# Start-up of the tower kernel: six half-height weight stages, constant loads moved to the sync queue, new table row order, new first-chunk timetable for the hot tables

A Trainium2 kernel in raw Bass, reviewed for correctness before it was run.

## The reference

~~~python
import numpy as np
import jax
import jax.numpy as jnp
def _softmax(x, axis=-1):
    return jax.nn.softmax(x, axis=axis)
def _gelu(x):
    return jax.nn.gelu(x, approximate=True)
def _silu(x):
    return jax.nn.silu(x)
def _sigmoid(x):
    return jax.nn.sigmoid(x)
def _layernorm(x, axis=-1, eps=1e-05):
    m = jnp.mean(x, axis=axis, keepdims=True)
    v = jnp.var(x, axis=axis, keepdims=True)
    return (x - m) / jnp.sqrt(v + eps)
def _scatter_add(tgt, idx, src, axis=0):
    return tgt.at[idx].add(src)
def _segment_sum(src, seg, n):
    return jax.ops.segment_sum(src, seg, n)
kernel_name = 'mk_dlrm_tower_d1_rec_r8_9e22c7'
def setup_inputs(seed: int=0):
    np.random.seed(seed)
    _w = jnp.asarray
    def _rec_inputs():
        import jax
        import jax.numpy as jnp
        _tk = jax.random.key(seed)
        dense_ctx = jax.random.normal(jax.random.fold_in(_tk, 190), (2048, 16), jnp.float32)
        ids = jnp.stack([jax.random.randint(jax.random.fold_in(_tk, 200 + f), (2048,), 0, v, jnp.int32) for f, v in enumerate([1250, 1250, 12500, 1250, 1250, 12500, 1000, 12500, 1250, 12500, 1250, 125000, 12500, 125000, 1250, 12500, 125000, 125000, 12500, 125000, 1250, 1250, 12500, 1000, 12500, 125000, 1000, 12500, 1250, 12500, 1000, 1250, 1000, 12500, 1000, 1000, 1250, 12500, 1250, 1000])], axis=1)
        tbl_0 = 0.05 * jax.random.normal(jax.random.fold_in(_tk, 500 + 0), (1250, 32), jnp.float32)
        tbl_1 = 0.05 * jax.random.normal(jax.random.fold_in(_tk, 500 + 1), (1250, 32), jnp.float32)
        tbl_2 = 0.05 * jax.random.normal(jax.random.fold_in(_tk, 500 + 2), (12500, 32), jnp.float32)
        tbl_3 = 0.05 * jax.random.normal(jax.random.fold_in(_tk, 500 + 3), (1250, 32), jnp.float32)
        tbl_4 = 0.05 * jax.random.normal(jax.random.fold_in(_tk, 500 + 4), (1250, 32), jnp.float32)
        tbl_5 = 0.05 * jax.random.normal(jax.random.fold_in(_tk, 500 + 5), (12500, 32), jnp.float32)
        tbl_6 = 0.05 * jax.random.normal(jax.random.fold_in(_tk, 500 + 6), (1000, 32), jnp.float32)
        tbl_7 = 0.05 * jax.random.normal(jax.random.fold_in(_tk, 500 + 7), (12500, 32), jnp.float32)
        tbl_8 = 0.05 * jax.random.normal(jax.random.fold_in(_tk, 500 + 8), (1250, 32), jnp.float32)
        tbl_9 = 0.05 * jax.random.normal(jax.random.fold_in(_tk, 500 + 9), (12500, 32), jnp.float32)
        tbl_10 = 0.05 * jax.random.normal(jax.random.fold_in(_tk, 500 + 10), (1250, 32), jnp.float32)
        tbl_11 = 0.05 * jax.random.normal(jax.random.fold_in(_tk, 500 + 11), (125000, 32), jnp.float32)
        tbl_12 = 0.05 * jax.random.normal(jax.random.fold_in(_tk, 500 + 12), (12500, 32), jnp.float32)
        tbl_13 = 0.05 * jax.random.normal(jax.random.fold_in(_tk, 500 + 13), (125000, 32), jnp.float32)
        tbl_14 = 0.05 * jax.random.normal(jax.random.fold_in(_tk, 500 + 14), (1250, 32), jnp.float32)
        tbl_15 = 0.05 * jax.random.normal(jax.random.fold_in(_tk, 500 + 15), (12500, 32), jnp.float32)
        tbl_16 = 0.05 * jax.random.normal(jax.random.fold_in(_tk, 500 + 16), (125000, 32), jnp.float32)
        tbl_17 = 0.05 * jax.random.normal(jax.random.fold_in(_tk, 500 + 17), (125000, 32), jnp.float32)
        tbl_18 = 0.05 * jax.random.normal(jax.random.fold_in(_tk, 500 + 18), (12500, 32), jnp.float32)
        tbl_19 = 0.05 * jax.random.normal(jax.random.fold_in(_tk, 500 + 19), (125000, 32), jnp.float32)
        tbl_20 = 0.05 * jax.random.normal(jax.random.fold_in(_tk, 500 + 20), (1250, 32), jnp.float32)
        tbl_21 = 0.05 * jax.random.normal(jax.random.fold_in(_tk, 500 + 21), (1250, 32), jnp.float32)
        tbl_22 = 0.05 * jax.random.normal(jax.random.fold_in(_tk, 500 + 22), (12500, 32), jnp.float32)
        tbl_23 = 0.05 * jax.random.normal(jax.random.fold_in(_tk, 500 + 23), (1000, 32), jnp.float32)
        tbl_24 = 0.05 * jax.random.normal(jax.random.fold_in(_tk, 500 + 24), (12500, 32), jnp.float32)
        tbl_25 = 0.05 * jax.random.normal(jax.random.fold_in(_tk, 500 + 25), (125000, 32), jnp.float32)
        tbl_26 = 0.05 * jax.random.normal(jax.random.fold_in(_tk, 500 + 26), (1000, 32), jnp.float32)
        tbl_27 = 0.05 * jax.random.normal(jax.random.fold_in(_tk, 500 + 27), (12500, 32), jnp.float32)
        tbl_28 = 0.05 * jax.random.normal(jax.random.fold_in(_tk, 500 + 28), (1250, 32), jnp.float32)
        tbl_29 = 0.05 * jax.random.normal(jax.random.fold_in(_tk, 500 + 29), (12500, 32), jnp.float32)
        tbl_30 = 0.05 * jax.random.normal(jax.random.fold_in(_tk, 500 + 30), (1000, 32), jnp.float32)
        tbl_31 = 0.05 * jax.random.normal(jax.random.fold_in(_tk, 500 + 31), (1250, 32), jnp.float32)
        tbl_32 = 0.05 * jax.random.normal(jax.random.fold_in(_tk, 500 + 32), (1000, 32), jnp.float32)
        tbl_33 = 0.05 * jax.random.normal(jax.random.fold_in(_tk, 500 + 33), (12500, 32), jnp.float32)
        tbl_34 = 0.05 * jax.random.normal(jax.random.fold_in(_tk, 500 + 34), (1000, 32), jnp.float32)
        tbl_35 = 0.05 * jax.random.normal(jax.random.fold_in(_tk, 500 + 35), (1000, 32), jnp.float32)
        tbl_36 = 0.05 * jax.random.normal(jax.random.fold_in(_tk, 500 + 36), (1250, 32), jnp.float32)
        tbl_37 = 0.05 * jax.random.normal(jax.random.fold_in(_tk, 500 + 37), (12500, 32), jnp.float32)
        tbl_38 = 0.05 * jax.random.normal(jax.random.fold_in(_tk, 500 + 38), (1250, 32), jnp.float32)
        tbl_39 = 0.05 * jax.random.normal(jax.random.fold_in(_tk, 500 + 39), (1000, 32), jnp.float32)
        _rk = jax.random.fold_in(_tk, 7)
        W_top1 = 0.0354441 * jax.random.normal(jax.random.fold_in(_tk, 801), (796, 512), jnp.float32)
        W_top2 = 0.0441942 * jax.random.normal(jax.random.fold_in(_tk, 802), (512, 256), jnp.float32)
        W_top3 = 0.0625 * jax.random.normal(jax.random.fold_in(_tk, 803), (256, 1), jnp.float32)
        b_top1 = jnp.zeros((512,), jnp.float32)
        b_top2 = jnp.zeros((256,), jnp.float32)
        return (dense_ctx, ids, tbl_0, tbl_1, tbl_2, tbl_3, tbl_4, tbl_5, tbl_6, tbl_7, tbl_8, tbl_9, tbl_10, tbl_11, tbl_12, tbl_13, tbl_14, tbl_15, tbl_16, tbl_17, tbl_18, tbl_19, tbl_20, tbl_21, tbl_22, tbl_23, tbl_24, tbl_25, tbl_26, tbl_27, tbl_28, tbl_29, tbl_30, tbl_31, tbl_32, tbl_33, tbl_34, tbl_35, tbl_36, tbl_37, tbl_38, tbl_39, W_top1, b_top1, W_top2, b_top2, W_top3)
    dense_ctx, ids, tbl_0, tbl_1, tbl_2, tbl_3, tbl_4, tbl_5, tbl_6, tbl_7, tbl_8, tbl_9, tbl_10, tbl_11, tbl_12, tbl_13, tbl_14, tbl_15, tbl_16, tbl_17, tbl_18, tbl_19, tbl_20, tbl_21, tbl_22, tbl_23, tbl_24, tbl_25, tbl_26, tbl_27, tbl_28, tbl_29, tbl_30, tbl_31, tbl_32, tbl_33, tbl_34, tbl_35, tbl_36, tbl_37, tbl_38, tbl_39, W_top1, b_top1, W_top2, b_top2, W_top3 = _rec_inputs()
    def _L0_rec_setup():
        import jax, jax.numpy as jnp
        import numpy as np
        NUM_FIELDS = 40
        _I_IDX, _J_IDX = np.triu_indices(NUM_FIELDS, k=1)
        key = jax.random.key(seed)
        k1, k2 = jax.random.split(key)
        batch, num_fields, embed_dim = (1024, NUM_FIELDS, 32)
        num_interactions = num_fields * (num_fields - 1) // 2
        embeddings = jax.random.normal(k1, (batch, num_fields, embed_dim), dtype=jnp.float32)
        W = jax.random.normal(k2, (num_interactions, embed_dim, embed_dim), dtype=jnp.float32)
        return {'embeddings': embeddings, 'W': W}
    _L0_rec_all = _L0_rec_setup()
    _L0_rec_in = {k: v for k, v in _L0_rec_all.items() if k in ('W',)}
    del _L0_rec_all
    return {'dense_ctx': dense_ctx, 'ids': ids, 'tbl_0': tbl_0, 'tbl_1': tbl_1, 'tbl_2': tbl_2, 'tbl_3': tbl_3, 'tbl_4': tbl_4, 'tbl_5': tbl_5, 'tbl_6': tbl_6, 'tbl_7': tbl_7, 'tbl_8': tbl_8, 'tbl_9': tbl_9, 'tbl_10': tbl_10, 'tbl_11': tbl_11, 'tbl_12': tbl_12, 'tbl_13': tbl_13, 'tbl_14': tbl_14, 'tbl_15': tbl_15, 'tbl_16': tbl_16, 'tbl_17': tbl_17, 'tbl_18': tbl_18, 'tbl_19': tbl_19, 'tbl_20': tbl_20, 'tbl_21': tbl_21, 'tbl_22': tbl_22, 'tbl_23': tbl_23, 'tbl_24': tbl_24, 'tbl_25': tbl_25, 'tbl_26': tbl_26, 'tbl_27': tbl_27, 'tbl_28': tbl_28, 'tbl_29': tbl_29, 'tbl_30': tbl_30, 'tbl_31': tbl_31, 'tbl_32': tbl_32, 'tbl_33': tbl_33, 'tbl_34': tbl_34, 'tbl_35': tbl_35, 'tbl_36': tbl_36, 'tbl_37': tbl_37, 'tbl_38': tbl_38, 'tbl_39': tbl_39, 'W_top1': W_top1, 'b_top1': b_top1, 'W_top2': W_top2, 'b_top2': b_top2, 'W_top3': W_top3, 'L0_rec_W': _L0_rec_in['W']}
def reference(dense_ctx, ids, tbl_0, tbl_1, tbl_2, tbl_3, tbl_4, tbl_5, tbl_6, tbl_7, tbl_8, tbl_9, tbl_10, tbl_11, tbl_12, tbl_13, tbl_14, tbl_15, tbl_16, tbl_17, tbl_18, tbl_19, tbl_20, tbl_21, tbl_22, tbl_23, tbl_24, tbl_25, tbl_26, tbl_27, tbl_28, tbl_29, tbl_30, tbl_31, tbl_32, tbl_33, tbl_34, tbl_35, tbl_36, tbl_37, tbl_38, tbl_39, W_top1, b_top1, W_top2, b_top2, W_top3, L0_rec_W):
    import jax
    import jax.numpy as jnp
    def _L0_rec_ref(embeddings, W):
        import jax, jax.numpy as jnp
        import numpy as np
        NUM_FIELDS = 40
        _I_IDX, _J_IDX = np.triu_indices(NUM_FIELDS, k=1)
        vi = embeddings[:, _I_IDX, :]
        vj = embeddings[:, _J_IDX, :]
        return jnp.einsum('bke,kef,bkf->bk', vi, W, vj)
    e = jnp.stack([tbl_0[ids[:, 0]], tbl_1[ids[:, 1]], tbl_2[ids[:, 2]], tbl_3[ids[:, 3]], tbl_4[ids[:, 4]], tbl_5[ids[:, 5]], tbl_6[ids[:, 6]], tbl_7[ids[:, 7]], tbl_8[ids[:, 8]], tbl_9[ids[:, 9]], tbl_10[ids[:, 10]], tbl_11[ids[:, 11]], tbl_12[ids[:, 12]], tbl_13[ids[:, 13]], tbl_14[ids[:, 14]], tbl_15[ids[:, 15]], tbl_16[ids[:, 16]], tbl_17[ids[:, 17]], tbl_18[ids[:, 18]], tbl_19[ids[:, 19]], tbl_20[ids[:, 20]], tbl_21[ids[:, 21]], tbl_22[ids[:, 22]], tbl_23[ids[:, 23]], tbl_24[ids[:, 24]], tbl_25[ids[:, 25]], tbl_26[ids[:, 26]], tbl_27[ids[:, 27]], tbl_28[ids[:, 28]], tbl_29[ids[:, 29]], tbl_30[ids[:, 30]], tbl_31[ids[:, 31]], tbl_32[ids[:, 32]], tbl_33[ids[:, 33]], tbl_34[ids[:, 34]], tbl_35[ids[:, 35]], tbl_36[ids[:, 36]], tbl_37[ids[:, 37]], tbl_38[ids[:, 38]], tbl_39[ids[:, 39]]], axis=1)
    z = _L0_rec_ref(e, L0_rec_W)
    z = z.reshape(z.shape[0], -1)
    h = jnp.concatenate([z, dense_ctx], axis=1)
    h = jnp.maximum(h @ W_top1 + b_top1, 0.0)
    h = jnp.maximum(h @ W_top2 + b_top2, 0.0)
    y = h @ W_top3
    return y
_drawn_inputs = setup_inputs
def setup_inputs(seed=0):
    import zlib
    import numpy as np
    out = dict(_drawn_inputs(seed))
    spreads = {'b_top1': (0.0, 0.1), 'b_top2': (0.0, 0.1)}
    factors = {}
    for name, (base, spread) in spreads.items():
        noise = np.random.default_rng([zlib.crc32(name.encode()), seed]).standard_normal(out[name].shape)
        drawn = base * np.exp(spread * noise) if base else spread * noise
        out[name] = jnp.asarray(drawn.astype(out[name].dtype))
    for name, factor in factors.items():
        out[name] = (out[name] * factor).astype(out[name].dtype)
    return out
~~~

## The kernel before

This version passed the check below.

~~~python
from contextlib import ExitStack
import concourse.bass as bass
from concourse import mybir
F32 = mybir.dt.float32
F32R = mybir.dt.float32r
I32 = mybir.dt.int32
ALU = mybir.AluOpType
ACT = mybir.ActivationFunctionType
P = 128
BATCH, FIELDS, EMB = 2048, 40, 32
DENSE = 16
H1, H2 = 512, 256
TILES = BATCH // P
CHUNK = 2 * P
CHUNKS = BATCH // CHUNK
O1, O2 = H1 // P, H2 // P
BLOCK, SMALL = 16, 8
HOT = (6, 23, 26, 30)
HOTS = len(HOT)
ORDER = [f for f in range(FIELDS) if f not in HOT] + list(HOT)
GATHERED = FIELDS - HOTS
GROUP = 8
GROUPS = 5
A1, A2, B1, B2, S1 = range(GROUPS)
GROUP_SIZE = [GROUP, GROUP, GROUP, GROUP, SMALL - HOTS]
RAWS, ETS = 6, 3
QUARTER = 4
V_A, V_B, V_S, V_ROW = 0, 24, 48, 60
VOCAB, PART = 1000, 125
PARTS = VOCAB // PART
PAIRS = HOTS // 2
HOT_RING = 3
SLOTS = 25
PIECES, A_BANKS = 2 * SLOTS, 3
CLASSES = 7
CLASS_OF = [s // 4 for s in range(24)] + [6]
CLASS_END = [3, 7, 11, 15, 19, 23, 24]
ROWS = [120, 128, 120, 128, 128, 128, 112]
BUF_OF = [0, 1, 0, 1, 0, 1, 2]
OWN, CROSS = (0, 2), (1, 3, 4, 5)
Z_BANKS = 2
def sources_of_slot(s):
    k, at = CLASS_OF[s], s % 4
    if k in OWN:
        base = 0 if k == 0 else BLOCK
        n = 8 if at < 2 else 7
        return [(base + 4 * at + u, 256 * u, [base + (4 * at + u + 1 + i) % BLOCK for i in range(n)]) for u in range(4)]
    if k in CROSS:
        first = {1: BLOCK, 3: BLOCK + GROUP, 4: 2 * BLOCK, 5: 2 * BLOCK}[k] + 2 * at
        base = BLOCK if k == 5 else 0
        return [(first + u, 512 * u, [base + i for i in range(BLOCK)]) for u in range(2)]
    out = []
    for j in range(SMALL):
        n = 4 if j < 4 else 3
        out.append((2 * BLOCK + j, 128 * j if j < 4 else 512 + 96 * (j - 4),
                    [2 * BLOCK + (j + 1 + i) % SMALL for i in range(n)]))
    return out
def k_base(s):
    k, at = CLASS_OF[s], s % 4
    if k in OWN and at > 1:
        return 64 + 28 * (at - 2)
    return 0 if k == 6 else 32 * at
SOURCES = [sources_of_slot(s) for s in range(SLOTS)]
W_WIDTH = [sum(EMB * len(x[2]) for x in SOURCES[s]) for s in range(SLOTS)]
W_AT = [sum(W_WIDTH[:s]) for s in range(SLOTS + 1)]
assert len({frozenset((j, i)) for x in SOURCES for j, _, met in x for i in met}) == FIELDS * (FIELDS - 1) // 2
assert W_AT[SLOTS] == FIELDS * (FIELDS - 1) // 2 * EMB
HI_AT = [-9, -7, -2, 2, 8]
T_AT = [-8, -6, -1, 3, 9]
COPY_AT = [-7, -5, 0, 4, 10]
V_AT = [-5, -4, -1, 3, 11]
V_LAST = [19, 19, 23, 23, 24]
ET_FROM = [0, 2, 4, 10, 16]
ET_LAST = [9 - SLOTS, 15 - SLOTS, 24 - SLOTS, 1, 3]
HOT_AT = [[-23 + 3 * k for k in range(PARTS)], [1 + 2 * k for k in range(PARTS)]]
HOT_FIRST = [-9 + k for k in range(PARTS)]
HOT_COPY_AT = [0, 16]
HOT_FROM = [18, 19]
HOT_V_AT = 18
HOT_V_COPY_AT = [19, SLOTS + 1]
SUM_AT = [[end + 2 + i for i in range(4)] for end in CLASS_END[:6]] + [[29]]
Z_COPY_AT = [9, 13, 17, 21, 25, 29, 30]
R_AT = [[16, 17], [18, 19], [20, 21], [22, 23], [26, 27], [30, 31], [32, 33]]
R_FIRST = [[26, 26], [27, 27], [28, 28], [29, 29], [30, 30], [31, 31], [32, 33]]
R_RELU_AT = 34
T2_AT = [35, 36]
T2_RELU_AT = 37
T3_AT, Y_AT = 38, 39
DENSE_AT = 12
W_AHEAD = 10
STAGE = 3
FIRST = -W_AHEAD - STAGE
END = TILES * SLOTS
LAST = END + Y_AT - SLOTS + 1
def groups_at(n, at):
    return [(t, g) for g in range(GROUPS) for t in [(n - at[g]) // SLOTS]
            if (n - at[g]) % SLOTS == 0 and 0 <= t < TILES]
def tile_at(n, at):
    t, rest = divmod(n - at, SLOTS)
    return t if rest == 0 and 0 <= t < TILES else None
def hot_at(n):
    out = []
    for p in range(PAIRS):
        for k in range(PARTS):
            at = HOT_AT[p][k]
            c, rest = divmod(n - at, 2 * SLOTS)
            if rest == 0 and 0 < c < CHUNKS or c == 0 and rest == 0 and p:
                out.append((c, p, k))
            if p == 0 and n == HOT_FIRST[k]:
                out.append((0, p, k))
    return out
def chunk_at(n, at):
    c, rest = divmod(n - at, 2 * SLOTS)
    return c if rest == 0 and 0 <= c < CHUNKS else None
def sums_at(n):
    out = []
    for k in range(CLASSES):
        count = 8 if k == 6 else EMB
        for i, at in enumerate(SUM_AT[k]):
            if (t := tile_at(n, at)) is not None:
                out.append((t, k, range(count * i // len(SUM_AT[k]), count * (i + 1) // len(SUM_AT[k])), count))
    return out
def rows_gathered(q):
    return 16 * sum(GROUP_SIZE[r % GROUPS] for r in range(q % RAWS, q + 1, RAWS))
HELD_BEFORE = [4 - CLASSES, 5 - CLASSES, 0, 1, 2, 3, 6 - CLASSES]
def build(nc, ids, ids_hot, tables, w, dense, w1, b1, w2, b2, w3, ident, pick, rows, out):
    with ExitStack() as ctx:
        def sb(name, shape, dt=F32):
            return ctx.enter_context(nc.sbuf_tensor(name, shape, dt))
        def psum(name, shape):
            return ctx.enter_context(nc.psum_tensor(name, shape, F32))
        def sem(name):
            return ctx.enter_context(nc.semaphore(name))
        w_sb = sb("w_sb", [P, W_AT[SLOTS]])
        ids_sb = sb("ids_sb", [P, 2, QUARTER, GATHERED], I32)
        raw = sb("raw", [P, RAWS, GROUP, EMB])
        hl = sb("hl", [P, GROUP, 2, EMB])
        et = sb("et", [P, ETS, GROUP, P])
        et_hot = sb("et_hot", [P, HOTS, CHUNK])
        vt = sb("vt", [P, EMB, V_ROW])
        prod = sb("prod", [P, 2, EMB, P])
        prod_s = sb("prod_s", [P, EMB, 28])
        zt = sb("zt", [P, CLASSES, P])
        w1_sb = sb("w1_sb", [P, CLASSES, H1])
        w2_sb = sb("w2_sb", [P, O1, H2])
        w3_sb = sb("w3_sb", [P, O2])
        b1_sb = sb("b1_sb", [P, O1])
        b2_sb = sb("b2_sb", [P, O2])
        h1_sb = sb("h1_sb", [P, O1, P])
        h2_sb = sb("h2_sb", [P, O2, P])
        y_sb = sb("y_sb", [1, P])
        id_sb = sb("id_sb", [P, P])
        pick_sb = sb("pick_sb", [P, EMB])
        table = sb("table", [P, HOTS, PARTS, 2, EMB])
        hot_ids = sb("hot_ids", [P, 2, CHUNK], I32)
        rows_sb = sb("rows_sb", [P, PARTS])
        hot = sb("hot", [P, HOT_RING, 2, CHUNK])
        stage = [w1_sb[:].rearrange("p k o -> p (k o)")[:, 1024 * i:1024 * i + 1024] for i in range(STAGE)]
        table_in = prod[0:PART, 1].rearrange("p e k -> p (e k)")[:, 0:HOTS * PARTS * EMB] \
            .rearrange("p (f k e) -> p f k e", f=HOTS, k=PARTS)
        pick_in = prod[:, 1, EMB - 1, 0:EMB]
        a_ps = psum("a_ps", [P, A_BANKS, 512])
        z_ps = psum("z_ps", [P, Z_BANKS, 512])
        t_ps = psum("t_ps", [P, GROUP // 2, P])
        o_ps = psum("o_ps", [P, 2, CHUNK])
        h_ps = psum("h_ps", [P, O1, P])
        const_in = sem("const_in")
        ids_in = [sem(f"ids_in{i}") for i in range(2)]
        tables_in = sem("tables_in")
        top_in = sem("top_in")
        w_in = [sem(f"w_in{i}") for i in range(STAGE)]
        w_high = sem("w_high")
        w_low = sem("w_low")
        pick_ready = sem("pick_ready")
        table_high = sem("table_high")
        table_low = sem("table_low")
        gathered = [sem(f"gathered{i}") for i in range(RAWS)]
        h_split = sem("h_split")
        l_split = sem("l_split")
        e_transposed = sem("e_transposed")
        e_copied = sem("e_copied")
        et_in = [sem(f"et_in{i}") for i in range(ETS)]
        v_ready = sem("v_ready")
        hot_ids_in = sem("hot_ids_in")
        hot_distance = sem("hot_distance")
        hot_ready = sem("hot_ready")
        hot_read = sem("hot_read")
        hot_copied = sem("hot_copied")
        hot_in = [sem(f"hot_in{p}") for p in range(PAIRS)]
        hot_v_done = sem("hot_v_done")
        hot_v_ready = sem("hot_v_ready")
        a_ready = sem("a_ready")
        multiplied = sem("multiplied")
        z_summed = sem("z_summed")
        z_copied = sem("z_copied")
        z_read = sem("z_read")
        dense_in = sem("dense_in")
        h1_ready = sem("h1_ready")
        top2_done = sem("top2_done")
        h2_ready = sem("h2_ready")
        top3_done = sem("top3_done")
        y_ready = sem("y_ready")
        y_out = sem("y_out")
        block = ctx.enter_context(nc.Block())
        @block.sync
        def _(sp):
            def weights_of(s):
                if s >= STAGE:
                    sp.wait_ge(w_low, s - STAGE + 1)
                for r in range(4):
                    sp.dma_start(stage[s % STAGE][EMB * r:EMB * r + EMB, 0:W_WIDTH[s]],
                                 w[:, W_AT[s]:W_AT[s + 1]]).then_inc(w_in[s % STAGE], 16)
            def ids_of(h):
                if h >= 2:
                    sp.wait_ge(v_ready, GROUPS * QUARTER * (h - 1))
                sp.dma_start(ids_sb[:, h % 2], ids[:, QUARTER * h:QUARTER * h + QUARTER]).then_inc(ids_in[h % 2], 16)
            def hot_ids_of(c, p):
                if 2 * c + p:
                    sp.wait_ge(hot_distance, PARTS * (2 * c + p))
                sp.dma_start(hot_ids[0:PART], ids_hot[2 * p:2 * p + 2, CHUNK * c:CHUNK * c + CHUNK]
                             .unsqueeze(0).broadcast_to([PART, 2, CHUNK])).then_inc(hot_ids_in, 16)
            def sources_of(t, g):
                q, size = GROUPS * t + g, GROUP_SIZE[g]
                n = q % ETS
                sp.wait_ge(e_copied, q + 1)
                sp.dma_start(et[64:128, n, 0:size:2, :], et[0:64, n, 0:size:2, :]).then_inc(et_in[n], 16)
                sp.dma_start(et[0:64, n, 1:size:2, :], et[64:128, n, 1:size:2, :]).then_inc(et_in[n], 16)
            def hot_sources_of(c, p):
                sp.wait_ge(hot_copied, 2 * c + p + 1)
                sp.dma_start(et_hot[64:128, 2 * p:2 * p + 2, :], et_hot[0:64, 2 * p:2 * p + 2, :]).then_inc(hot_in[p], 16)
            def dense_of(t):
                if t:
                    sp.wait_ge(z_read, CLASSES * t)
                sp.dma_start(zt[112:128, CLASSES - 1, :], dense[:, P * t:P * t + P]).then_inc(dense_in, 16)
            def result_of(t):
                sp.wait_ge(y_ready, t + 1)
                sp.dma_start(out[:, P * t:P * t + P], y_sb[:]).then_inc(y_out, 16)
            ids_of(0)
            ids_of(1)
            hot_ids_of(0, 0)
            for n in range(FIRST, LAST):
                if 0 <= n - FIRST < SLOTS:
                    weights_of(n - FIRST)
                if n == SLOTS - W_AHEAD + 1:
                    sp.wait_ge(w_low, SLOTS)
                    sp.dma_start(w1_sb[:], w1).then_inc(top_in, 16)
                    sp.dma_start(w2_sb[:], w2).then_inc(top_in, 16)
                for c, p, k in hot_at(n + 2):
                    if k == PARTS - 1 and 2 * c + p + 1 < 2 * CHUNKS:
                        hot_ids_of(c + p, 1 - p)
                for t, g in groups_at(n, COPY_AT):
                    sources_of(t, g)
                for p in range(PAIRS):
                    if (c := chunk_at(n, HOT_COPY_AT[p])) is not None:
                        hot_sources_of(c, p)
                if (t := tile_at(n, DENSE_AT)) is not None:
                    dense_of(t)
                if (t := tile_at(n, Y_AT)) is not None:
                    result_of(t)
                if (t := tile_at(n, SLOTS - 1)) is not None and t % QUARTER == 0 and 0 < t < TILES - QUARTER:
                    ids_of(t // QUARTER + 1)
            sp.wait_ge(y_out, 16 * TILES)
        @block.gpsimd
        def _(pool):
            for t in range(TILES):
                if t % QUARTER == 0:
                    pool.wait_ge(ids_in[t // QUARTER % 2], 16 * (t // QUARTER // 2 + 1))
                for g in range(GROUPS):
                    q = GROUPS * t + g
                    if q >= RAWS:
                        pool.wait_ge(l_split, q - RAWS + 1)
                        pool.wait_ge(v_ready, q - RAWS + 1)
                    for i in range(GROUP_SIZE[g]):
                        f = GROUP * g + i
                        pool.indirect_dma_start(
                            out=raw[:, q % RAWS, i, :], out_offset=None, in_=tables[f],
                            in_offset=bass.IndirectOffsetOnAxis(
                                ap=ids_sb[:, t // QUARTER % 2, t % QUARTER, f:f + 1], axis=0),
                        ).then_inc(gathered[q % RAWS], 16)
        @block.tensor
        def _(pe):
            mm = nc.tensor.matmul
            def sources(t, g):
                q = GROUPS * t + g
                pe.wait_ge(l_split, q + 1)
                if q:
                    pe.wait_ge(e_copied, q)
                for u in range(GROUP_SIZE[g] // 2):
                    pair = hl[:, 2 * u:2 * u + 2].rearrange("p f s e -> p (f s e)")
                    last = nc.tensor.transpose(t_ps[:, u, :], pair, id_sb[:])
                last.then_inc(e_transposed, 1)
            def hot_sources(c, p, k):
                unit = PARTS * (2 * c + p) + k
                if unit == 0:
                    pe.wait_ge(table_low, 1)
                if k == 0 and p:
                    pe.wait_ge(hot_copied, 2 * c + 1)
                elif k == 0 and c:
                    pe.wait_ge(hot_v_ready, 2 * c)
                pe.wait_ge(hot_ready, unit + 1)
                for i in range(2):
                    of = table[0:PART, 2 * p + i, k].rearrange("p s e -> p (s e)")
                    last = mm(o_ps[0:64, i, :], of.bitcast(F32R),
                              hot[0:PART, unit % HOT_RING, i, :].bitcast(F32R),
                              start=k == 0 and i == 0, stop=k == PARTS - 1, skip_group_check=True)
                last.then_inc(hot_read, 1)
            def hot_values(c):
                for p in range(PAIRS):
                    pe.wait_ge(hot_in[p], 16 * (c + 1))
                for h in range(2):
                    for i in range(HOTS):
                        last = mm(o_ps[:, 0, P * h + EMB * i:P * h + EMB * i + EMB],
                                  et_hot[:, i, P * h:P * h + P].bitcast(F32R), pick_sb[:].bitcast(F32R),
                                  start=h == 0 and i == 0, stop=True, skip_group_check=True)
                last.then_inc(hot_v_done, 1)
            def a_of(x):
                (t, piece), bank = divmod(x, PIECES), x % A_BANKS
                s, half = divmod(piece, 2)
                if x >= A_BANKS:
                    pe.wait_ge(multiplied, x - A_BANKS + 1)
                if t == 0 and half == 0:
                    pe.wait_ge(w_low, s + 1)
                if half == 0:
                    for g in range(GROUPS):
                        if ET_FROM[g] == s:
                            q = GROUPS * t + g
                            pe.wait_ge(et_in[q % ETS], 32 * (q // ETS + 1))
                    for p in range(PAIRS):
                        if HOT_FROM[p] == s and t % 2 == 0:
                            pe.wait_ge(hot_in[p], 16 * (t // 2 + 1))
                at = W_AT[s]
                for j, column, met in SOURCES[s]:
                    width = EMB * len(met)
                    if column // 512 == half:
                        if j < GATHERED:
                            of = et[:, (GROUPS * t + j // GROUP) % ETS, j % GROUP, :]
                        else:
                            of = et_hot[:, j - GATHERED, P * (t % 2):P * (t % 2) + P]
                        last = mm(a_ps[:, bank, column % 512:column % 512 + width], of.bitcast(F32R),
                                  w_sb[:, at:at + width].bitcast(F32R), start=True, stop=True, skip_group_check=True)
                    at += width
                last.then_inc(a_ready, 1)
            def sums_of(t, k, places, count):
                c, rows = CLASSES * t + k, ROWS[k]
                if places[0] == 0:
                    pe.wait_ge(multiplied, PIECES * t + 2 * CLASS_END[k] + 2)
                    if c >= Z_BANKS:
                        pe.wait_ge(z_copied, c - Z_BANKS + 1)
                for e in places:
                    if k == CLASSES - 1:
                        of = prod_s[:].rearrange("p e k -> p (e k)")[:, rows * e:rows * e + rows]
                    else:
                        of = prod[:, BUF_OF[k], e, 0:rows]
                    last = mm(z_ps[0:rows, c % Z_BANKS, 0:P], of, id_sb[:], is_transpose=True,
                              start=e == 0, stop=e == count - 1, skip_group_check=True)
                if places[-1] == count - 1:
                    last.then_inc(z_summed, 1)
            def top1(t, k, half):
                if half == 0:
                    pe.wait_ge(z_copied, CLASSES * t + k + 1)
                    if k == 0:
                        if t:
                            pe.wait_ge(y_ready, t)
                        else:
                            pe.wait_ge(top_in, 16 * 5)
                    if k == CLASSES - 1:
                        pe.wait_ge(dense_in, 16 * (t + 1))
                rows = P if k == CLASSES - 1 else ROWS[k]
                for o in (2 * half, 2 * half + 1):
                    last = mm(h_ps[:, o, :], w1_sb[0:rows, k, P * o:P * o + P], zt[0:rows, k, :],
                              start=k == 0 and o == 0, stop=k == CLASSES - 1, skip_group_check=True)
                if half:
                    last.then_inc(z_read, 1)
            def top2(t, half):
                if half == 0:
                    pe.wait_ge(h1_ready, t + 1)
                for k in (2 * half, 2 * half + 1):
                    for o in range(O2):
                        last = mm(h_ps[:, o, :], w2_sb[:, k, P * o:P * o + P], h1_sb[:, k, :],
                                  start=k == 0 and o == 0, stop=k == O1 - 1, skip_group_check=True)
                if half:
                    last.then_inc(top2_done, 1)
            def top3(t):
                pe.wait_ge(h2_ready, t + 1)
                for k in range(O2):
                    last = mm(h_ps[0:1, 0, :], w3_sb[:, k:k + 1], h2_sb[:, k, :], start=k == 0, stop=k == O2 - 1)
                last.then_inc(top3_done, 1)
            pe.wait_ge(const_in, 16 * 3)
            pe.wait_ge(pick_ready, 1)
            for n in range(FIRST, LAST):
                if 0 <= n < END:
                    a_of(2 * n)
                for t, k, places, count in sums_at(n):
                    sums_of(t, k, places, count)
                for t, g in groups_at(n, T_AT):
                    sources(t, g)
                if 0 <= n < END:
                    a_of(2 * n + 1)
                for c, p, k in hot_at(n):
                    hot_sources(c, p, k)
                if (c := chunk_at(n, HOT_V_AT)) is not None:
                    hot_values(c)
                for k in range(CLASSES):
                    for half in range(2):
                        t = 0 if n == R_FIRST[k][half] else tile_at(n, R_AT[k][half]) or None
                        if t is not None:
                            top1(t, k, half)
                for half in range(2):
                    if (t := tile_at(n, T2_AT[half])) is not None:
                        top2(t, half)
                if (t := tile_at(n, T3_AT)) is not None:
                    top3(t)
        @block.scalar
        def _(act):
            copy = nc.scalar.activation
            def weights_high(s):
                act.wait_ge(w_in[s % STAGE], 64 * (s // STAGE + 1))
                copy(w_sb[:, W_AT[s]:W_AT[s + 1]].bitcast(F32R), stage[s % STAGE][:, 0:W_WIDTH[s]],
                     ACT.Copy).then_inc(w_high, 1)
            def split_high(t, g):
                q, size = GROUPS * t + g, GROUP_SIZE[g]
                act.wait_ge(gathered[q % RAWS], rows_gathered(q))
                if q:
                    act.wait_ge(e_transposed, q)
                copy(hl[:, 0:size, 0, :].bitcast(F32R), raw[:, q % RAWS, 0:size, :], ACT.Copy).then_inc(h_split, 1)
            def copy_sources(t, g):
                q, half = GROUPS * t + g, GROUP_SIZE[g] // 2
                n = q % ETS
                act.wait_ge(e_transposed, q + 1)
                if SLOTS * t + ET_LAST[g] >= 0:
                    act.wait_ge(a_ready, 2 * (SLOTS * t + ET_LAST[g] + 1))
                copy(et[0:64, n, 0:2 * half:2, :].bitcast(F32R), t_ps[0:64, 0:half], ACT.Copy)
                copy(et[64:128, n, 1:2 * half:2, :].bitcast(F32R), t_ps[64:128, 0:half], ACT.Copy).then_inc(e_copied, 1)
            def met_fields(t, g):
                q, size = GROUPS * t + g, GROUP_SIZE[g]
                act.wait_ge(gathered[q % RAWS], rows_gathered(q))
                if t:
                    act.wait_ge(multiplied, 2 * (SLOTS * (t - 1) + V_LAST[g] + 1))
                of = raw[:, q % RAWS, 0:size, :].rearrange("p f e -> p e f")
                at = [V_A, V_A + GROUP, V_B, V_B + GROUP, V_S][g]
                last = copy(vt[:, :, at:at + size], of, ACT.Copy)
                if g in (A1, B1):
                    last = copy(vt[:, :, at + BLOCK:at + BLOCK + GROUP], of, ACT.Copy)
                if g == S1:
                    last = copy(vt[:, :, at + SMALL:at + SMALL + 3], of[:, :, 0:3], ACT.Copy)
                last.then_inc(v_ready, 1)
            def hot_distances(c, p, k):
                unit = PARTS * (2 * c + p) + k
                act.wait_ge(hot_ids_in, 16 * (2 * c + p + 1))
                if unit == 0:
                    act.wait_ge(const_in, 16 * 3)
                if unit >= HOT_RING:
                    act.wait_ge(hot_read, unit - HOT_RING + 1)
                copy(hot[0:PART, unit % HOT_RING].bitcast(F32R), hot_ids[0:PART], ACT.Abs,
                     bias=rows_sb[0:PART, k:k + 1]).then_inc(hot_distance, 1)
            def hot_rows(c, p, k):
                unit = PARTS * (2 * c + p) + k
                act.wait_ge(hot_distance, unit + 1)
                of = hot[0:PART, unit % HOT_RING]
                copy(of.bitcast(F32R), of, ACT.Relu, bias=1.0, scale=-1.0).then_inc(hot_ready, 1)
            def copy_hot(c, p):
                act.wait_ge(hot_read, PARTS * (2 * c + p + 1))
                if c:
                    act.wait_ge(a_ready, PIECES * 2 * c)
                copy(et_hot[0:64, 2 * p:2 * p + 2, :].bitcast(F32R), o_ps[0:64], ACT.Copy).then_inc(hot_copied, 1)
            def hot_met(t):
                act.wait_ge(hot_v_done, t // 2 + 1)
                if t:
                    act.wait_ge(multiplied, PIECES * t)
                of = o_ps[:, 0, P * (t % 2):P * (t % 2) + P].rearrange("p (f e) -> p e f", f=HOTS)
                copy(vt[:, :, V_S + SMALL - HOTS:V_S + SMALL], of, ACT.Copy).then_inc(hot_v_ready, 1)
            def copy_sums(t, k):
                c, rows = CLASSES * t + k, ROWS[k]
                act.wait_ge(z_summed, c + 1)
                if t:
                    act.wait_ge(z_read, c - CLASSES + 1)
                copy(zt[0:rows, k, :], z_ps[0:rows, c % Z_BANKS, 0:P], ACT.Copy).then_inc(z_copied, 1)
            def relu1(t):
                act.wait_ge(z_read, CLASSES * (t + 1))
                for o in range(O1):
                    last = copy(h1_sb[:, o, :], h_ps[:, o, :], ACT.Relu, bias=b1_sb[:, o:o + 1])
                last.then_inc(h1_ready, 1)
            def relu2(t):
                act.wait_ge(top2_done, t + 1)
                for o in range(O2):
                    last = copy(h2_sb[:, o, :], h_ps[:, o, :], ACT.Relu, bias=b2_sb[:, o:o + 1])
                last.then_inc(h2_ready, 1)
            def result(t):
                act.wait_ge(top3_done, t + 1)
                if t:
                    act.wait_ge(y_out, 16 * t)
                copy(y_sb[:], h_ps[0:1, 0, :], ACT.Copy).then_inc(y_ready, 1)
            act.dma_start(id_sb[:], ident).then_inc(const_in, 16)
            act.dma_start(rows_sb[0:PART], rows).then_inc(const_in, 16)
            act.dma_start(pick_in, pick).then_inc(const_in, 16)
            for i in range(HOTS):
                act.dma_start(table_in[:, i], tables[GATHERED + i].rearrange("(k p) e -> p k e", p=PART)).then_inc(tables_in, 16)
            act.dma_start(b1_sb[:], b1).then_inc(top_in, 16)
            act.dma_start(b2_sb[:], b2).then_inc(top_in, 16)
            act.dma_start(w3_sb[:], w3).then_inc(top_in, 16)
            for n in range(FIRST, LAST):
                if 0 <= n + W_AHEAD < SLOTS:
                    weights_high(n + W_AHEAD)
                if n == -W_AHEAD + 1:
                    act.wait_ge(tables_in, 16 * HOTS)
                    copy(table[0:PART, :, :, 0, :].bitcast(F32R), table_in, ACT.Copy).then_inc(table_high, 1)
                for c, p, k in hot_at(n + 1):
                    hot_rows(c, p, k)
                for t, g in groups_at(n, HI_AT):
                    split_high(t, g)
                for t, g in groups_at(n, COPY_AT):
                    copy_sources(t, g)
                for p in range(PAIRS):
                    if (c := chunk_at(n, HOT_COPY_AT[p])) is not None:
                        copy_hot(c, p)
                for k in range(CLASSES):
                    if (t := tile_at(n, Z_COPY_AT[k])) is not None:
                        copy_sums(t, k)
                for t, g in groups_at(n, V_AT):
                    met_fields(t, g)
                for h in range(2):
                    if (c := chunk_at(n, HOT_V_COPY_AT[h])) is not None:
                        hot_met(2 * c + h)
                if (t := tile_at(n, R_RELU_AT)) is not None:
                    relu1(t)
                if (t := tile_at(n, T2_RELU_AT)) is not None:
                    relu2(t)
                if (t := tile_at(n, Y_AT)) is not None:
                    result(t)
                for c, p, k in hot_at(n + 2):
                    hot_distances(c, p, k)
        @block.vector
        def _(dve):
            tt = nc.vector.tensor_tensor
            def weights_low(s):
                dve.wait_ge(w_high, s + 1)
                low = w_sb[64:128, W_AT[s]:W_AT[s + 1]]
                tt(low.bitcast(F32R), stage[s % STAGE][64:128, 0:W_WIDTH[s]], low, ALU.subtract).then_inc(w_low, 1)
            def split_low(t, g):
                q, size = GROUPS * t + g, GROUP_SIZE[g]
                dve.wait_ge(h_split, q + 1)
                tt(hl[:, 0:size, 1, :].bitcast(F32R), raw[:, q % RAWS, 0:size, :], hl[:, 0:size, 0, :],
                   ALU.subtract).then_inc(l_split, 1)
            def windows(place, count, width):
                of = vt[:, :, place:place + width]
                step, offset = of.ap[0], of.offset
                return bass.AP(of.tensor, offset, [list(step), [1, count], [V_ROW, EMB], [1, width]])
            def multiply(x):
                t, piece = divmod(x, PIECES)
                s, half = divmod(piece, 2)
                k, at, column = CLASS_OF[s], s % 4, k_base(s)
                dve.wait_ge(a_ready, x + 1)
                if half == 0:
                    if s == 0 or k != CLASS_OF[s - 1]:
                        held = CLASSES * t + HELD_BEFORE[k] + 1
                        if held > 0:
                            dve.wait_ge(z_summed, held)
                    for g, first in ((A2, 0), (B2, 8), (S1, 24)):
                        if s == first:
                            dve.wait_ge(v_ready, GROUPS * t + g + 1)
                    if k == CLASSES - 1:
                        dve.wait_ge(hot_v_ready, t + 1)
                a = a_ps[:, x % A_BANKS]
                if k in CROSS:
                    place, column = V_B if k == 5 else V_A, column + BLOCK * half
                    tt(prod[:, BUF_OF[k], :, column:column + BLOCK], a.rearrange("p (e i) -> p e i", e=EMB),
                       vt[:, :, place:place + BLOCK], ALU.mult).then_inc(multiplied, 1)
                    return
                if k in OWN:
                    count, width = 2, 8 if at < 2 else 7
                    place = (V_A if k == 0 else V_B) + 4 * at + 2 * half + 1
                    to = prod[:, BUF_OF[k], :, column + 2 * width * half:column + 2 * width * (half + 1)]
                    of = a.rearrange("p (j x) -> p j x", j=2)[:, :, 0:EMB * width]
                else:
                    count, width, place = 4, 4 - half, V_S + 4 * half + 1
                    to = prod_s[:, :, 16 * half:16 * half + 4 * width]
                    of = a[:, 0:4 * EMB * width].rearrange("p (j x) -> p j x", j=4)
                tt(to.rearrange("p e (j i) -> p j e i", j=count), of.rearrange("p j (e i) -> p j e i", e=EMB),
                   windows(place, count, width), ALU.mult).then_inc(multiplied, 1)
            dve.wait_ge(const_in, 16 * 3)
            nc.vector.tensor_copy(pick_sb[:].bitcast(F32R), pick_in).then_inc(pick_ready, 1)
            for n in range(FIRST, LAST):
                if 0 <= n + W_AHEAD < SLOTS:
                    weights_low(n + W_AHEAD)
                if n == -W_AHEAD + 1:
                    dve.wait_ge(table_high, 1)
                    tt(table[0:PART, :, :, 1, :].bitcast(F32R), table_in, table[0:PART, :, :, 0, :],
                       ALU.subtract).then_inc(table_low, 1)
                if 0 <= n < END:
                    multiply(2 * n)
                    multiply(2 * n + 1)
                for t, g in groups_at(n, HI_AT):
                    split_low(t, g)
def kernel(**inputs):
    import numpy as np
    import concourse.bacc as bacc
    from concourse.bass_utils import run_bass_kernel_spmd
    nc = bacc.Bacc("TRN2", target_bir_lowering=False, num_devices=1)
    arrays = {}
    def given(name, a):
        arrays[name] = np.ascontiguousarray(a)
        return nc.dram_tensor(name, a.shape, mybir.dt.from_np(a.dtype), kind="ExternalInput").ap()
    i_of, j_of = np.triu_indices(FIELDS, k=1)
    pair = -np.ones((FIELDS, FIELDS), np.int64)
    pair[i_of, j_of] = np.arange(len(i_of))
    ids_in = np.asarray(inputs["ids"])
    ids = ids_in[:, ORDER[:GATHERED]].reshape(TILES, P, GATHERED).transpose(1, 0, 2)
    w_in = np.asarray(inputs["L0_rec_W"])
    w = np.zeros((EMB, W_AT[SLOTS]), w_in.dtype)
    w1_in = np.asarray(inputs["W_top1"])
    w1 = np.zeros((P, CLASSES, H1), w1_in.dtype)
    for s in range(SLOTS):
        at, row = W_AT[s], k_base(s)
        for j, _, met in SOURCES[s]:
            block = w[:, at:at + EMB * len(met)].reshape(EMB, EMB, len(met))
            for n, i in enumerate(met):
                source, other = ORDER[j], ORDER[i]
                k = pair[min(source, other), max(source, other)]
                block[:, :, n] = w_in[k] if source < other else w_in[k].T
                if CLASS_OF[s] < CLASSES - 1:
                    w1[row + n, CLASS_OF[s]] = w1_in[k]
                else:
                    w1[row + n:112:28, -1] = w1_in[k]
            w[:, at:at + EMB * len(met)] = block.reshape(EMB, -1)
            at, row = at + EMB * len(met), row + len(met)
    w1[112:128, -1] = w1_in[len(i_of):]
    pick = np.zeros((P, EMB), np.float32)
    pick[0:EMB] = pick[EMB:2 * EMB] = np.eye(EMB)
    args = [
        given("ids_d", ids),
        given("ids_hot_d", ids_in[:, ORDER[GATHERED:]].T),
        [given(f"tbl_{f}_d", np.asarray(inputs[f"tbl_{f}"])) for f in ORDER],
        given("w_d", w),
        given("dense_d", np.asarray(inputs["dense_ctx"]).T),
        given("w_top1_d", w1),
        given("b_top1_d", np.asarray(inputs["b_top1"]).reshape(O1, P).T),
        given("w_top2_d", np.asarray(inputs["W_top2"]).reshape(O1, P, H2).transpose(1, 0, 2)),
        given("b_top2_d", np.asarray(inputs["b_top2"]).reshape(O2, P).T),
        given("w_top3_d", np.asarray(inputs["W_top3"]).reshape(O2, P).T),
        given("ident_d", np.eye(P, dtype=np.float32)),
        given("pick_d", pick),
        given("rows_d", -(np.arange(PARTS)[None, :] * PART + np.arange(PART)[:, None]).astype(np.float32)),
    ]
    y = nc.dram_tensor("y_d", (1, BATCH), F32, kind="ExternalOutput").ap()
    build(nc, *args, y)
    r = run_bass_kernel_spmd(nc, [arrays], core_ids=[0])
    return r.results[0]["y_d"].reshape(BATCH, 1)
~~~

## The change

The change shortens the run-in before the first tile. Each weight slot is staged on 64 partitions instead of 128, so six stages fit in the space of three and each slot needs two DMAs instead of four. Even slots keep the rounded weights in the lower half of `w_sb` and odd slots in the upper half, with the remainder in the other half. The hot-table work of chunk 0 moves to slots 0 to 16 of tile 0, the hot tables are loaded with eight contiguous rows per partition, and the loads not needed at once are issued later, from the sync engine.

~~~diff
--- before.py
+++ after.py
@@ -72,10 +72,11 @@
 V_LAST = [19, 19, 23, 23, 24]
 ET_FROM = [0, 2, 4, 10, 16]
 ET_LAST = [9 - SLOTS, 15 - SLOTS, 24 - SLOTS, 1, 3]
 HOT_AT = [[-23 + 3 * k for k in range(PARTS)], [1 + 2 * k for k in range(PARTS)]]
-HOT_FIRST = [-9 + k for k in range(PARTS)]
 HOT_COPY_AT = [0, 16]
+HOT_FIRST = [[9 * p + k for k in range(PARTS)] for p in range(PAIRS)]
+HOT_FIRST_COPY_AT = [8, 17]
 HOT_FROM = [18, 19]
 HOT_V_AT = 18
 HOT_V_COPY_AT = [19, SLOTS + 1]
 SUM_AT = [[end + 2 + i for i in range(4)] for end in CLASS_END[:6]] + [[29]]
@@ -86,11 +87,11 @@
 T2_AT = [35, 36]
 T2_RELU_AT = 37
 T3_AT, Y_AT = 38, 39
 DENSE_AT = 12
-W_AHEAD = 10
-STAGE = 3
-FIRST = -W_AHEAD - STAGE
+W_AHEAD = 14
+STAGE = 6
+FIRST = -W_AHEAD - 2
 END = TILES * SLOTS
 LAST = END + Y_AT - SLOTS + 1
 def groups_at(n, at):
     return [(t, g) for g in range(GROUPS) for t in [(n - at[g]) // SLOTS]
@@ -101,14 +102,20 @@
 def hot_at(n):
     out = []
     for p in range(PAIRS):
         for k in range(PARTS):
-            at = HOT_AT[p][k]
-            c, rest = divmod(n - at, 2 * SLOTS)
-            if rest == 0 and 0 < c < CHUNKS or c == 0 and rest == 0 and p:
+            c, rest = divmod(n - HOT_AT[p][k], 2 * SLOTS)
+            if rest == 0 and 0 < c < CHUNKS:
                 out.append((c, p, k))
-            if p == 0 and n == HOT_FIRST[k]:
+            if n == HOT_FIRST[p][k]:
                 out.append((0, p, k))
+    return out
+def hot_copies_at(n):
+    out = [(0, p) for p in range(PAIRS) if n == HOT_FIRST_COPY_AT[p]]
+    for p in range(PAIRS):
+        c, rest = divmod(n - HOT_COPY_AT[p], 2 * SLOTS)
+        if rest == 0 and 0 < c < CHUNKS:
+            out.append((c, p))
     return out
 def chunk_at(n, at):
     c, rest = divmod(n - at, 2 * SLOTS)
     return c if rest == 0 and 0 <= c < CHUNKS else None
@@ -154,9 +161,10 @@
         table = sb("table", [P, HOTS, PARTS, 2, EMB])
         hot_ids = sb("hot_ids", [P, 2, CHUNK], I32)
         rows_sb = sb("rows_sb", [P, PARTS])
         hot = sb("hot", [P, HOT_RING, 2, CHUNK])
-        stage = [w1_sb[:].rearrange("p k o -> p (k o)")[:, 1024 * i:1024 * i + 1024] for i in range(STAGE)]
+        w1_flat = w1_sb[:].rearrange("p k o -> p (k o)")
+        stage = [w1_flat[64 * (i % 2):64 * (i % 2) + 64, 1024 * (i // 2):1024 * (i // 2) + 1024] for i in range(STAGE)]
         table_in = prod[0:PART, 1].rearrange("p e k -> p (e k)")[:, 0:HOTS * PARTS * EMB] \
             .rearrange("p (f k e) -> p f k e", f=HOTS, k=PARTS)
         pick_in = prod[:, 1, EMB - 1, 0:EMB]
         a_ps = psum("a_ps", [P, A_BANKS, 512])
@@ -206,9 +214,9 @@
         def _(sp):
             def weights_of(s):
                 if s >= STAGE:
                     sp.wait_ge(w_low, s - STAGE + 1)
-                for r in range(4):
+                for r in range(2):
                     sp.dma_start(stage[s % STAGE][EMB * r:EMB * r + EMB, 0:W_WIDTH[s]],
                                  w[:, W_AT[s]:W_AT[s + 1]]).then_inc(w_in[s % STAGE], 16)
             def ids_of(h):
                 if h >= 2:
@@ -224,8 +232,19 @@
                 n = q % ETS
                 sp.wait_ge(e_copied, q + 1)
                 sp.dma_start(et[64:128, n, 0:size:2, :], et[0:64, n, 0:size:2, :]).then_inc(et_in[n], 16)
                 sp.dma_start(et[0:64, n, 1:size:2, :], et[64:128, n, 1:size:2, :]).then_inc(et_in[n], 16)
+            def tables_of():
+                for i in range(HOTS):
+                    sp.dma_start(table_in[:, i], tables[GATHERED + i].rearrange("(p k) e -> p k e", p=PART)) \
+                        .then_inc(tables_in, 16)
+            def top_of():
+                sp.wait_ge(w_low, SLOTS)
+                sp.dma_start(w1_sb[:], w1).then_inc(top_in, 16)
+                sp.dma_start(w2_sb[:], w2).then_inc(top_in, 16)
+                sp.dma_start(b1_sb[:], b1).then_inc(top_in, 16)
+                sp.dma_start(b2_sb[:], b2).then_inc(top_in, 16)
+                sp.dma_start(w3_sb[:], w3).then_inc(top_in, 16)
             def hot_sources_of(c, p):
                 sp.wait_ge(hot_copied, 2 * c + p + 1)
                 sp.dma_start(et_hot[64:128, 2 * p:2 * p + 2, :], et_hot[0:64, 2 * p:2 * p + 2, :]).then_inc(hot_in[p], 16)
             def dense_of(t):
@@ -235,25 +254,27 @@
             def result_of(t):
                 sp.wait_ge(y_ready, t + 1)
                 sp.dma_start(out[:, P * t:P * t + P], y_sb[:]).then_inc(y_out, 16)
             ids_of(0)
-            ids_of(1)
-            hot_ids_of(0, 0)
+            for s in range(STAGE - 2):
+                weights_of(s)
             for n in range(FIRST, LAST):
-                if 0 <= n - FIRST < SLOTS:
-                    weights_of(n - FIRST)
+                if STAGE - 2 <= n - FIRST + STAGE - 2 < SLOTS:
+                    weights_of(n - FIRST + STAGE - 2)
+                if n == FIRST + 2:
+                    hot_ids_of(0, 0)
+                    tables_of()
+                if n == FIRST + 4:
+                    ids_of(1)
                 if n == SLOTS - W_AHEAD + 1:
-                    sp.wait_ge(w_low, SLOTS)
-                    sp.dma_start(w1_sb[:], w1).then_inc(top_in, 16)
-                    sp.dma_start(w2_sb[:], w2).then_inc(top_in, 16)
+                    top_of()
                 for c, p, k in hot_at(n + 2):
                     if k == PARTS - 1 and 2 * c + p + 1 < 2 * CHUNKS:
                         hot_ids_of(c + p, 1 - p)
                 for t, g in groups_at(n, COPY_AT):
                     sources_of(t, g)
-                for p in range(PAIRS):
-                    if (c := chunk_at(n, HOT_COPY_AT[p])) is not None:
-                        hot_sources_of(c, p)
+                for c, p in hot_copies_at(n):
+                    hot_sources_of(c, p)
                 if (t := tile_at(n, DENSE_AT)) is not None:
                     dense_of(t)
                 if (t := tile_at(n, Y_AT)) is not None:
                     result_of(t)
@@ -413,10 +434,11 @@
         @block.scalar
         def _(act):
             copy = nc.scalar.activation
             def weights_high(s):
-                act.wait_ge(w_in[s % STAGE], 64 * (s // STAGE + 1))
-                copy(w_sb[:, W_AT[s]:W_AT[s + 1]].bitcast(F32R), stage[s % STAGE][:, 0:W_WIDTH[s]],
+                half = 64 * (s % 2)
+                act.wait_ge(w_in[s % STAGE], 32 * (s // STAGE + 1))
+                copy(w_sb[half:half + 64, W_AT[s]:W_AT[s + 1]].bitcast(F32R), stage[s % STAGE][:, 0:W_WIDTH[s]],
                      ACT.Copy).then_inc(w_high, 1)
             def split_high(t, g):
                 q, size = GROUPS * t + g, GROUP_SIZE[g]
                 act.wait_ge(gathered[q % RAWS], rows_gathered(q))
@@ -492,28 +514,22 @@
                 copy(y_sb[:], h_ps[0:1, 0, :], ACT.Copy).then_inc(y_ready, 1)
             act.dma_start(id_sb[:], ident).then_inc(const_in, 16)
             act.dma_start(rows_sb[0:PART], rows).then_inc(const_in, 16)
             act.dma_start(pick_in, pick).then_inc(const_in, 16)
-            for i in range(HOTS):
-                act.dma_start(table_in[:, i], tables[GATHERED + i].rearrange("(k p) e -> p k e", p=PART)).then_inc(tables_in, 16)
-            act.dma_start(b1_sb[:], b1).then_inc(top_in, 16)
-            act.dma_start(b2_sb[:], b2).then_inc(top_in, 16)
-            act.dma_start(w3_sb[:], w3).then_inc(top_in, 16)
             for n in range(FIRST, LAST):
                 if 0 <= n + W_AHEAD < SLOTS:
                     weights_high(n + W_AHEAD)
-                if n == -W_AHEAD + 1:
+                if n == -4:
                     act.wait_ge(tables_in, 16 * HOTS)
                     copy(table[0:PART, :, :, 0, :].bitcast(F32R), table_in, ACT.Copy).then_inc(table_high, 1)
                 for c, p, k in hot_at(n + 1):
                     hot_rows(c, p, k)
                 for t, g in groups_at(n, HI_AT):
                     split_high(t, g)
                 for t, g in groups_at(n, COPY_AT):
                     copy_sources(t, g)
-                for p in range(PAIRS):
-                    if (c := chunk_at(n, HOT_COPY_AT[p])) is not None:
-                        copy_hot(c, p)
+                for c, p in hot_copies_at(n):
+                    copy_hot(c, p)
                 for k in range(CLASSES):
                     if (t := tile_at(n, Z_COPY_AT[k])) is not None:
                         copy_sums(t, k)
                 for t, g in groups_at(n, V_AT):
@@ -533,10 +549,12 @@
         def _(dve):
             tt = nc.vector.tensor_tensor
             def weights_low(s):
                 dve.wait_ge(w_high, s + 1)
-                low = w_sb[64:128, W_AT[s]:W_AT[s + 1]]
-                tt(low.bitcast(F32R), stage[s % STAGE][64:128, 0:W_WIDTH[s]], low, ALU.subtract).then_inc(w_low, 1)
+                half = 64 * (s % 2)
+                high = w_sb[half:half + 64, W_AT[s]:W_AT[s + 1]]
+                low = w_sb[64 - half:128 - half, W_AT[s]:W_AT[s + 1]]
+                tt(low.bitcast(F32R), stage[s % STAGE][:, 0:W_WIDTH[s]], high, ALU.subtract).then_inc(w_low, 1)
             def split_low(t, g):
                 q, size = GROUPS * t + g, GROUP_SIZE[g]
                 dve.wait_ge(h_split, q + 1)
                 tt(hl[:, 0:size, 1, :].bitcast(F32R), raw[:, q % RAWS, 0:size, :], hl[:, 0:size, 0, :],
@@ -581,9 +599,9 @@
             nc.vector.tensor_copy(pick_sb[:].bitcast(F32R), pick_in).then_inc(pick_ready, 1)
             for n in range(FIRST, LAST):
                 if 0 <= n + W_AHEAD < SLOTS:
                     weights_low(n + W_AHEAD)
-                if n == -W_AHEAD + 1:
+                if n == -4:
                     dve.wait_ge(table_high, 1)
                     tt(table[0:PART, :, :, 1, :].bitcast(F32R), table_in, table[0:PART, :, :, 0, :],
                        ALU.subtract).then_inc(table_low, 1)
                 if 0 <= n < END:
@@ -638,9 +656,9 @@
         given("b_top2_d", np.asarray(inputs["b_top2"]).reshape(O2, P).T),
         given("w_top3_d", np.asarray(inputs["W_top3"]).reshape(O2, P).T),
         given("ident_d", np.eye(P, dtype=np.float32)),
         given("pick_d", pick),
-        given("rows_d", -(np.arange(PARTS)[None, :] * PART + np.arange(PART)[:, None]).astype(np.float32)),
+        given("rows_d", -(np.arange(PART)[:, None] * PARTS + np.arange(PARTS)[None, :]).astype(np.float32)),
     ]
     y = nc.dram_tensor("y_d", (1, BATCH), F32, kind="ExternalOutput").ap()
     build(nc, *args, y)
     r = run_bass_kernel_spmd(nc, [arrays], core_ids=[0])
~~~

## The check

The check is the build for the chip, then a run in the instruction-level simulator with its race detector on. The run must end, and the outputs must be finite and agree with the reference within bounds. The ways it can end:

A. it passes
B. a data race: two accesses to the same memory (SBUF, PSUM or DRAM) that nothing orders, a PSUM bank conflict among them
C. a semaphore race: a wait that different increments can meet, or an increment or clear that is not ordered with a wait and can change what the wait sees
D. deadlock or hang: instructions wait on each other for ever, whether the build finds the cycle, the simulator stops, or the run times out
E. NaN or inf turns up in an output or on the way
F. wrong values: finite, but they differ from the reference by more than the check allows
G. a read of memory that was never written or still holds another tile's data, or an access out of bounds
H. the build refuses the kernel: no space, an operand or instruction that the hardware rules do not allow, or a check of the builder such as low-precision accumulation
I. the chip stops the program with an error

## The review, before the run

**Weight stages.** `stage[i]` starts at partition `64 * (i % 2)`. STAGE is 6, so `s % 6` and `s % 2` agree in parity and `half = 64 * (s % 2)` names the same partitions. The three column blocks end at 3072, inside the 3584 columns of `w1_sb`, and the widest slot is 1024.
- SP loads slots 0 to 3 before its loop. The guard then gives `s = n + 20` for n = -16 to 4, which is slots 4 to 24, each once.
- Two DMAs add 32, matching `32 * (s // STAGE + 1)`.
- Reuse waits on `w_low >= s - 5`, which follows both the ACT and the DVE read of slot s - 6. At SP step n this is low slot n + 14, which DVE does first in its own step n, so there is no cycle.

**Halves of `w_sb`.** ACT writes `half`, and DVE writes the other half after `w_high`. Both halves of every slot's columns are therefore written before PE passes `w_low >= s + 1`.
- The rows of `et` and `et_hot` are high, low, high, low. Swapping [Wh, Wh, Wl, Wl] for [Wl, Wl, Wh, Wh] leaves the product the same apart from summation order.

**DVE operands.** The two SBUF inputs, `stage[...]` and `high`, both start at `half`, so the two-quadrant hang in the Trainium skill's "VectorE: DVE Perf Modes" does not arise. The output starts 64 partitions away. That page's refusal rule compares only the inputs, and starts 0 and 64 with 64 rows are aligned. This shifted output is the newest form of instruction here and deserves the least trust.

**Table order.** `"(p k) e -> p k e"` puts row 8p + k at partition p, part k. `rows_d` is now -(8p + k) with shape (125, 8), so the one-hot agrees. The 1024 columns of `table_in` lie clear of `pick_in` at column 3968. ACT waits for 64 on `tables_in`, which is four DMAs. DVE reads `table_in` at n = -4, and prod buffer 1 is first overwritten at n = 4.

**Hot units of chunk 0.** Units 0 to 7 run at n = 0 to 7 and units 8 to 15 at n = 9 to 16; unit 16 runs at 27. The order stays monotone.
- Ring of 3: unit 7's distances at ACT n = 5 need `hot_read >= 5`, which PE gives at n = 4. Unit 11 at ACT n = 10 needs 9, given at PE n = 9.
- `hot_ids`: SP n = 5 waits for `hot_distance >= 8`, reached at ACT n = 5. Its load is needed at ACT n = 7. SP n = 14 waits for 16, reached at ACT n = 14.
- `o_ps`: copy 0 at ACT n = 8 needs `hot_read >= 8`. Unit 8 at PE n = 9 waits `hot_copied >= 1`. Copy 1 at n = 17 needs 16, from PE n = 16. `hot_values(0)` at n = 18 waits on both `hot_in`, hence on both copies, so no bank access is unordered.
- Fields 36 and 37 are first used at slot 18, and 38 and 39 at slot 19. Both come after copies at 8 and 17 and wait on `hot_in`. Later chunks keep their old times, and `hot_copies_at` excludes c = 0 from the periodic list.

**Constants.** `top_of` waits `w_low >= 25` before overwriting the stages; DVE reaches that at n = 10 and SP issues at n = 12. Five DMAs give the 80 that PE awaits at n = 26. ACT's reads of `b1_sb` and `b2_sb` follow through `z_read` and `top2_done`.

**Cycles across queues.** At its new waits SP (n = -14 to 4, 5, 12, 14, 17) needs work from the same or an earlier step. The DMAs that work depends on were issued earlier: slot 17's weights at n = -3, group 2's sources at n = 0. `ids_of(1)` is needed only at tile 4. ACT's wait for tables at n = -4 follows SP's issue at n = -14.

**Uninitialised reads, space.** The DVE and ACT reads of `stage` cover exactly the 64 rows loaded. No buffer grew.

Chances: A 90, B 2, C 1, D 2, E 0.5, F 1.5, G 0.5, H 2, I 0.5.
Forecast: A

## The result

The version passed the check. It also gave the right result on a Trainium2 chip.

## Which parts matter

Each of these was run through the same check:

- the change without its part at lines 228 to 247 (from `def hot_sources_of(c, p):`) of the kernel before: deadlocked ("DeadlockException: Deadlock detected! / simulate(): machine quiescent with 15 timeline(s) still parked — deadlock: /   core 0 I-107: parked on SemWait { wait: SyncWait { sync_type: semaphore, id: 125, ant_name: Some("e_copied"), wait_mode: sem_ge_imm, wait_value: Some(3), wait_reg: None }, receive_overhead_ns: 0 }")
- the change without its part at lines 253 to 500 (from `for p in range(PAIRS):`) of the kernel before: was refused by the build ("AssertionError: activation partition size mismatch: AP[0] has 128 partitions, AP[1] has 64 partitions /   line 668, in kernel: build(nc, *args, y) /   line 435, in build: @block.scalar")
- the change without its part at lines 537 to 642 (from `low = w_sb[64:128, W_AT[s]:W_AT[s + 1]]`) of the kernel before: was refused by the build ("IndexError: slice (Some(64), Some(128), None) for dimension 0 is out of range [0, 64] for [64, 1024] /   line 661, in kernel: build(nc, *args, y) /   line 548, in build: @block.vector")

## Why

The version passed the check and gave the right result on the chip. The moved loads and waits gone through below have matching counts and ordering lines.

**Weight stages.** A slot's stage starts at partition `64 * (i % 2)`, and the readers use `half = 64 * (s % 2)`. STAGE is 6, an even number, so `s % STAGE` and `s % 2` have the same parity. Two DMAs raise `w_in` by 32, which is what `32 * (s // STAGE + 1)` expects. `sp.wait_ge(w_low, s - STAGE + 1)` follows both readers of slot s - 6, because DVE raises `w_low` only after it has waited for `w_high`. An odd STAGE would pair a stage with the wrong half (not run).

Two runs with a part left out bear on this. With the old `weights_high`, the build stopped at "AP[0] has 128 partitions, AP[1] has 64 partitions". With the old `weights_low`, the slice 64 to 128 was outside `[64, 1024]`. The three sides of the new stage shape must change together.

**Halves of `w_sb`.** ACT writes one half and DVE writes `64 - half:128 - half`. PE waits for `w_low`, so both halves are written. The `et` rows run high, low, high, low, so exchanging the two weight halves keeps the same four products. Reading `high` from the lower half for every slot would meet unwritten rows at slot 1 (not run).

**Loads moved to SP.** ACT waits `tables_in` for `16 * HOTS`, that is 64, and `tables_of` issues four DMAs. In the run without the SP part at lines 228 to 247, nothing loads the tables, because the ACT loads are gone as well. In code order ACT reaches that wait at n = -4, after `copy_sources` of groups 0 and 1 at n = -7 and -5. The copy of group 2 stands later, at n = 0, so `e_copied` stays at 2.

SP goes on to `sources_of(0, 2)` at n = 0 and waits there for 3, the value in the tool message. PE is held earlier, at n = -1, on `l_split`, so by this count the reported waiter is SP. SP waits for ACT, and ACT waits for an increment that no queue issues. The old SP code would also leave `top_in` at 32 against PE's 80, but that wait is not reached.

**Stages overlaid on `w1_sb`.** `top_of` waits `w_low` for 25 before it overwrites them. DVE reaches 25 at n = 10 and SP asks at n = 12. Its five DMAs give 80.

**Chunk 0 of the hot tables.** The units run on PE at n = 0 to 7 and 9 to 16, with copies at 8 and 17. Unit 8 waits `hot_copied` for 1 before it reuses `o_ps`. `hot_values(0)` at 18 waits on both `hot_in`. The ring wait of unit 7, for 5 reads, is met by PE at n = 4. A PE wait placed before the ACT step that feeds it could lock the start (not run).

**Table order.** `"(p k) e -> p k e"` puts row 8p + k in part k of partition p, and `rows_d` holds the negative of the same number. Changing only one of them would select other rows and give finite wrong values (not run).

**Not settled.** The two refusals stop at the first mismatched line, so they say nothing of the other lines in those parts, `rows_d` and `hot_copies_at` among them. No run shows whether the start became shorter.

## On a chip

The result says that this version was also right on a Trainium2 chip, so that question is closed for the run made, the shifted-partition subtraction included. The Trainium skill describes in "VectorE: DVE Perf Modes" a hang for two SBUF inputs that start in different quadrants. By the code, `stage[s % STAGE]` and `high` both start at `half`, so `weights_low` does not have that form.

## The review in hindsight

The forecast was right. The deciding step was to count each moved load against its wait. "ACT waits for 64 on `tables_in`, which is four DMAs" closes the place where the run without the SP part deadlocked, and "Five DMAs give the 80 that PE awaits" closes the next one.

The parity check of `s % 6` against `s % 2` closed the stage halves, and the chunk 0 timetable was worked out with step numbers rather than accepted.

The place it trusted least, the subtraction whose output starts 64 partitions from its inputs, held in the simulator and on the chip. Its caution there was reasonable, since only the start partitions of the inputs could be closed from a page. One small slip shows: its list of SP's new waits leaves out n = 8, where `hot_sources_of(0, 0)` waits for the copy that ACT makes in the same step.

## What to carry to other kernels

When constant loads move from one engine's queue to another, count the DMAs on the new queue against every wait on their semaphore. In the run without the new loads, the reported wait was on another semaphore, downstream of the missing one. When a staging buffer changes its partition height, change its loader, every reader and the semaphore count together; here an old reader on either compute engine was refused by the build. For a buffer that alternates halves, check that the ring length is even, so that the ring index and the half index keep the same parity.
